# A change to a kernel

A Trainium2 kernel in raw Bass. Each change is traced through the code before it is run; then its result is given, and at the end why.

## The inputs

From the reference program:

~~~python
kernel_name = 'mk_gnn_preln_d4_gnn_r8_776d1c'
~~~

The reference program's inputs, by name, type and shape:

~~~text
x: float32 [12500, 128]
src: int32 [200000]
dst: int32 [200000]
edge_attr_128: float32 [200000, 128]
edge_attr_3: float32 [200000, 3]
edge_type_8: int32 [200000]
edge_weight: float32 [200000]
L0_gnn_bases: float32 [4, 128, 128]
L0_gnn_w_comp: float32 [8, 4]
L1_gnn_W_up0: float32 [32, 32]
L1_gnn_W_up1: float32 [32, 32]
L1_gnn_mlp_w0: float32 [8, 64]
L1_gnn_mlp_b0: float32 [64]
L1_gnn_mlp_w1: float32 [64, 64]
L1_gnn_mlp_b1: float32 [64]
L1_gnn_mlp_w2: float32 [64, 128]
L1_gnn_mlp_b2: float32 [128]
L1_gnn_W_out0: float32 [64, 32]
L1_gnn_W_out1: float32 [64, 32]
L2_gnn_Wl: float32 [128, 128]
L2_gnn_bl: float32 [128]
L2_gnn_W0: float32 [128, 128]
L2_gnn_b0: float32 [128]
L2_gnn_W2: float32 [128, 128]
L2_gnn_b2: float32 [128]
L2_gnn_gamma: float32 [128]
L2_gnn_beta: float32 [128]
L3_gnn_W1: float32 [128, 128]
L3_gnn_b1: float32 [128]
L3_gnn_W2: float32 [128, 128]
L3_gnn_b2: float32 [128]
~~~

## The kernel

This version passes the check below. Parts that the changes do not touch are left out, as marked.

~~~python
import concourse.bass as bass
from concourse import mybir
from contextlib import ExitStack
P = 128
NODES = 12500
EDGES = 200000
FEAT = 128
RELS = 8
BASES = 4
MUL = 32
CENTERS = 8
GT = 8
IG = 4
IT = GT * IG
ITS = -(-EDGES // (P * IT))
GROUPS = ITS * IG
TILES = GROUPS * GT
W = 80
UNITS = 25
NB = 4 * UNITS
NP = NB * P
KV = -(-NP // W)
ADDR_MAX = NP - W
EPS = 1e-5
COPIES = 4
# ... lines 26 to 31 stand in the diff
EARLY = dict(bases=BASES * 128, wcomp=RELS * BASES, w0=128, w0t=128, b2a=128, b2b=128, kvec=KV, iota=128, before=128)
def offsets(table):
    at, out = 0, {}
# ... lines 35 to 38 left out
RES_AT, RES_N = offsets(RES)
EARLY_AT, EARLY_N = offsets(EARLY)
EARLY_FROM = 5120
def gnn_kernel(nc, x, src, dst, srcl, dstl, etype, eweight, radii, evec, rbf, resident, early, out):
    fp32 = mybir.dt.float32
    bf16 = mybir.dt.bfloat16
    i32 = mybir.dt.int32
    ALU = mybir.AluOpType
    ACT = mybir.ActivationFunctionType
    AX = mybir.AxisListType
    MAX = bass.bass_isa.ReduceOp.max
    ds = bass.ds
# ... lines 51 to 57 stand in the diff
    drow_d = nc.dram_tensor("drow_d", [GROUPS, GT * P], i16).ap()
    sidx = nc.dram_tensor("sidx", [ITS, P, IT], i32).ap()
    accs = [nc.dram_tensor(f"acc{c}", [NP, FEAT], fp32).ap() for c in range(COPIES)]
    ctx = ExitStack()
    with ctx:
        def sb(name, shape, dt=fp32):
            return ctx.enter_context(nc.sbuf_tensor(name, shape, dt))
        def sem(name):
            return ctx.enter_context(nc.semaphore(name))
        X = sb("X", [P, NB, FEAT])
        A0 = sb("A0", [P, NP])
        A1 = sb("A1", [P, NP])
        WORK = sb("WORK", [P, 9568])
        R = sb("R", [P, RES_N])
# ... lines 72 to 83 left out
        BANK = [ctx.enter_context(nc.psum_tensor(f"BANK{b}", [P, 512], fp32)) for b in range(8)]
        def res(name, rows=P):
            a, b = RES_AT[name]
            return R[0:rows, a:b]
        def work(at, n, rows=P):
            return WORK[0:rows, at:at + n]
# ... lines 90 to 96 left out
        h1 = work(7424, 512)
        h2 = work(7936, 512)
        emb = work(8448, 512)
        scals = work(8960, 256).rearrange("p (s t m) -> p s t m", s=2, t=4)
# ... lines 101 to 106 stand in the diff
        dst_bits = work(4096 + 2 * TILES, TILES).bitcast(bf16).rearrange("p (k n) -> p k n", k=2)
        rbf_t = A0[:, 0:2048].rearrange("p (s n) -> p s n", s=2)
        srow = A0[:, 2048:3072].bitcast(i16).rearrange("p (s n) -> p s n", s=2)
        drow = A0[:, 3072:4096].bitcast(i16).rearrange("p (s n) -> p s n", s=2)
# ... lines 111 to 119 left out
        hrow = work(1024, 512).rearrange("p (s b f) -> p s b f", s=2, b=2)
        hT = work(1536, 512).rearrange("p (s b f) -> p s b f", s=2, b=2)
        trow = work(2048, 512).rearrange("p (s b f) -> p s b f", s=2, b=2)
        stat = work(2560, 6 * NB).rearrange("p (b c) -> p b c", c=6)
        rstd = work(3160, NB)
        nmr = work(3260, NB)
# ... lines 126 to 128 left out
        t0row = work(6656, 2048).rearrange("p (s n) -> p s n", s=2)
        wall = work(3712, RELS * 128)
        gmin = work(8704, GROUPS)
        base = work(8900, GROUPS)
        dmax = work(9096, 2)
        kcmp = work(9100, KV)
# ... lines 135 to 146 stand in the diff
        part_i = A1[:, 5 * TILES:6 * TILES].bitcast(i32)
        earlier = A1[:, 5 * TILES:6 * TILES]
        sidx_f = A1[:, 6 * TILES:7 * TILES]
        sidx_i = A1[:, 7 * TILES:8 * TILES].bitcast(i32)
        beforeb = A1b[:, 25088:25088 + 128]
        dstl_i = A0[0:LIN, 4 * TILES:4 * TILES + 2048].bitcast(i32)
# ... lines 153 to 169 stand in the diff
        GATHER = (0, 1, 3, 4)
        COUNTED = (0, 3)
        rows_in = {p: [sem(f"rows_in{p}{j}") for j in range(IG)] for p in GATHER}
        idx_in = [sem(f"idx_in{h}") for h in range(2)]
        sel_ready = {p: sem(f"sel_ready{p}") for p in GATHER}
        aggs = {p: sem(f"aggs{p}") for p in GATHER}
# ... lines 176 to 181 stand in the diff
        s_wsel, s_t, s_scal, s_u = (sem(n) for n in ("s_wsel", "s_t", "s_scal", "s_u"))
        emb_pad = sem("emb_pad")
        s_dstl, s_srcl, s_rows16, s_rows_out, s_sidx, s_sidx_out = (
            sem(n) for n in ("s_dstl", "s_srcl", "s_rows16", "s_rows_out", "s_sidx", "s_sidx_out"))
# ... lines 186 to 199 left out
        hrow_ok, turned, ht_ok, made, row_ok = (sem(n) for n in ("hrow_ok", "turned", "ht_ok", "made", "row_ok"))
        made0, row0_a, row0_v = sem("made0"), sem("row0_a"), sem("row0_v")
        normed, affine, keep_ok = sem("normed"), sem("affine"), sem("keep_ok")
        fin = sem("fin")
        row_out = [sem(f"row_out{s}") for s in range(2)]
        carried = sem("carried")
        credits = [(staged, 2), (projected, 2), (added, 2), (hrow_ok, 2), (turned, 2), (ht_ok, 2), (made, 2),
# ... lines 207 to 213 stand in the diff
            eng.wait_ge(s_nr, 1)
            return eng.value_load(NRI[0:1, 0:1], min_val=1, max_val=KV + 1)
        def apart(eng):
# ... lines 217 to 222 stand in the diff
        STAGED = (1, 2, 4, 5)
        HROWS = (0, 1, 2)
        ROWS = (1, 2, 3, 4, 5)
        @block.sync
# ... lines 227 to 250 stand in the diff
                    sp.wait_ge(row0_a, 2 * i + s + 3)
                    sp.wait_ge(row0_v, 2 * i + s + 3)
# ... lines 253 to 268 stand in the diff
                    for s in range(2):
                        sp.wait_ge(row_ok, units_before(k, ROWS) + 2 * i + s + 3)
                        sp.dma_start(view[ds(4 * i + 2 * s, 2)].rearrange("b p f -> p b f"), trow[:, s])\
                          .then_inc(row_out[s], 16)
# ... lines 273 to 280 left out
            def index_pass(p):
                with sp.Fori(0, nr) as r:
                    with sp.Fori(0, ITS) as i:
                        n = r * ITS + i
                        for h in range(2):
                            load_indices(p, h, i, n)
                            for k in range(2 if p == 0 else 0):
                                g = 4 * n + 2 * h + k
# ... lines 289 to 300 stand in the diff
                    load_indices(1, 0, i, n)
                    sp.wait_ge(h1_mm, 4 * n + 1)
                    sp.dma_start(emb[0:64, :], emb_d[ds(i, 1)].rearrange("a q n -> (a q) n")).then_inc(emb_in, 16)
# ... lines 304 to 311 left out
            for acc in accs:
                sp.dma_start(acc.rearrange("(p b) f -> p (b f)", p=P), A0[:, :]).then_inc(zero_out, 16)
            store_rows(2, tabs[2])
            sp.wait_ge(zero_out, 16 * COPIES)
            for s in range(2):
                sp.wait_ge(row_out[s], stored(3))
            sp.dma_start(dsts_i, dst).then_inc(s_dsts, 16)
            with sp.Fori(0, nr) as r:
                sp.wait_ge(moved[2], 2 * r + 1)
                apart(sp)
                with sp.Fori(0, ITS) as i:
                    n = r * ITS + i
                    for j in range(IG):
# ... lines 325 to 335 left out
                        sp.dma_start(drow[0:W, k], drow_d[ds(4 * i + j, 1), :].to_broadcast([W, GT * P])).then_inc(rbf_in[k], 16)
# ... lines 337 to 341 left out
            for c in range(COPIES):
                sp.wait_ge(scat[c], 16 * 2 * GROUPS * nr)
                apart(sp)
            with sp.Fori(0, UNITS) as i:
                for s in range(2):
                    sp.wait_ge(projected, units_before(3, SUMS) + 2 * i + s + 1)
# ... lines 348 to 356 left out
            for s in range(2):
                sp.wait_ge(row_out[s], stored(6))
        @block.gpsimd
        def _(pool):
            pool.wait_ge(s_gmin, 1)
            pool.partition_all_reduce(base, gmin, P, MAX).then_inc(s_gall, 1)
# ... lines 363 to 369 stand in the diff
                    for j in range(IG):
                        if j % 2 == 0:
                            pool.wait_ge(idx_in[j // 2], 16 * (2 * ITS * nr + n + 1))
                        for t in range(GT):
# ... lines 374 to 383 left out
                            pool.indirect_dma_start(accs[c], bass.IndirectOffsetOnAxis(IDX[:, j // 2, col:col + 1], 0),
                                                    ring[:, j, t, :], None, compute_op=ALU.add).then_inc(scat[c], 16)
                with pool.Fori(0, nr) as r:
# ... lines 387 to 389 left out
                    for c in range(COPIES):
                        pool.wait_ge(scat[c], 16 * 2 * GROUPS * (r + 1))
            for p in range(5):
                for s in range(2):
                    pool.wait_ge(row_out[s], stored(p + 1))
# ... lines 395 to 417 left out
                if p == 0:
                    pool.wait_ge(acc_done[0], 2 + GROUPS * nr)
                    apart(pool)
                    pool.wait_ge(s_sidx_out, 16)
                    pool.memset(A1[:, :], 0.0).then_inc(s_zero1, 1)
                if p < 4:
                    pool.wait_ge(staged, 2 + units_before(p + 2, STAGED))
                    pool.memset(A0[:, :], 0.0).then_inc(s_zero0[p + 1], 1)
        @block.scalar
        def _(act):
            act.dma_start(R[:, :], resident).then_inc(s_res, 16)
            act.wait_ge(s_res, 16)
            def root(which):
                act.wait_ge(s_var, which + 1)
                nc.scalar.activation(rstd, var, ACT.Sqrt, bias=res("eps")).then_inc(s_sd, 1)
            def degree_roots(k):
                act.wait_ge(s_deg, k + 1)
                nc.scalar.activation(DEG[:, k], DEG[:, k], ACT.Sqrt).then_inc(s_degr, 1)
            def stage_sums(k):
                halves = (A0, A1) if k == 2 else (A0,)
                with act.Fori(0, UNITS) as i:
                    for s in range(2):
                        u = units_before(k, SUMS) + 2 * i + s
                        act.wait_ge(projected, u + 1)
                        for a, half in enumerate(halves):
                            last = nc.scalar.activation(stage[:, s, a, :], half[:, ds(256 * (2 * i + s), 256)], ACT.Copy)
# ... lines 444 to 469 stand in the diff
            root(1)
            def transposed_rows(k, which):
# ... lines 472 to 486 stand in the diff
            with act.Fori(0, nr) as r:
                with act.Fori(0, ITS) as i:
                    for j in range(IG):
                        g = 4 * (r * ITS + i) + j
                        act.wait_ge(h1_mm, g + 2)
                        act.wait_ge(h2_mm, g + 1)
                        nc.scalar.activation(h1, BANK[0][:, :], ACT.Silu, bias=res("mb0")).then_inc(h1_ok, 1)
                        act.wait_ge(h2_mm, g + 2)
                        act.wait_ge(w_mm, 2 * g + 1)
                        nc.scalar.activation(h2, BANK[1][:, :], ACT.Silu, bias=res("mb1")).then_inc(h2_ok, 1)
            act.wait_ge(acc_done[1], 2 + GROUPS * nr)
# ... lines 498 to 500 left out
            def silu2(m, s):
                act.wait_ge(c_mm, m + 5)
                act.wait_ge(m_mm, m + 1)
                nc.scalar.activation(hs2[:, s], BANK[s][:, :], ACT.Silu, bias=res("cb0")).then_inc(c_ok, 1)
            def copy_m(m, s):
                act.wait_ge(m_mm, m + 3)
                act.wait_ge(msg_ok[1], m + 7)
                nc.scalar.activation(mout[:, s], BANK[2 + s][:, :], ACT.Copy).then_inc(m_cp, 1)
# ... lines 509 to 555 left out
        def _(v):
            done = [0]
            def step(ins):
                done[0] += 1
                ins.then_inc(chain, 1)
                v.wait_ge(chain, done[0])
# ... lines 562 to 573 left out
            v.tensor_reduce(dmax[:, 0:1], DREL[:, :], AX.X, ALU.max).then_inc(s_dmax, 1)
# ... lines 575 to 580 left out
            v.tensor_scalar(NRW[:, :], NRW[:, :], float(W), None, ALU.mult).then_inc(s_nr, 1)
            v.wait_ge(s_dstl, 16)
            lin = dstl_i.rearrange("p (g n) -> p g n", g=2)
            step(v.tensor_reduce(low, lin, AX.X, ALU.min))
            v.tensor_tensor(dstl_s.rearrange("p (g n) -> p g n", g=2), lin,
                            low.unsqueeze(2).to_broadcast([LIN, 2, GT * P]), ALU.subtract).then_inc(s_rows16, 1)
            v.wait_ge(s_srcl, 16)
# ... lines 588 to 594 stand in the diff
            bases = early_w("bases").rearrange("p (b f) -> p b f", b=BASES)
            for rel in range(RELS):
                m = wall[:, 128 * rel:128 * rel + 128]
# ... lines 598 to 618 left out
            v.tensor_scalar(res("woa")[32:64, :], res("woa")[32:64, :], 3.0 ** -0.5, None, ALU.mult).then_inc(s_ew, 1)
            v.wait_ge(s_cmm, 1)
            v.tensor_copy(CW[:, :], BANK[7][:, 0:128]).then_inc(s_cok, 1)
            def finish_stats(which):
                v.wait_ge(stats, LASTU * (which + 1))
                step(v.tensor_tensor(mean, stat[:, :, 1], stat[:, :, 4], ALU.add))
                step(v.tensor_tensor(dif, stat[:, :, 1], stat[:, :, 4], ALU.subtract))
                step(v.tensor_tensor(var, stat[:, :, 2], stat[:, :, 5], ALU.add))
                step(v.tensor_tensor(dif, dif, dif, ALU.mult))
                step(v.tensor_scalar(dif, dif, 0.25, None, ALU.mult))
                v.scalar_tensor_tensor(out=var, in0=var, scalar=1.0 / FEAT, in1=dif, op0=ALU.mult, op1=ALU.add)\
                 .then_inc(s_var, 1)
                v.wait_ge(s_sd, which + 1)
                step(v.reciprocal(rstd, rstd))
                v.scalar_tensor_tensor(out=nmr, in0=mean, scalar=-0.5, in1=rstd, op0=ALU.mult, op1=ALU.mult)\
                 .then_inc(s_norm, 1)
            def row_stats(rows_of, b0):
                for b in range(2):
                    at = ds(b0 + b, 1)
                    last = v.bn_stats(stat[:, at, :].rearrange("p b c -> p (b c)"), rows_of(b))
# ... lines 639 to 685 stand in the diff
                if p == 1:
                    v.wait_ge(aggs[p], 2 * g + 2)
                else:
                    v.wait_ge(aggs[p], g + 3)
                at = sel[:, j % 2]
# ... lines 691 to 697 left out
            def accumulate(p, i, j, g):
                start = v.value_load(ADDR[0:1, ds(4 * i + j, 1)], min_val=0, max_val=ADDR_MAX)
                v.wait_ge(aggs[p], 2 * g + 6 if p == 1 else g + 5)
                v.wait_ge(acc_done[p], g + 2)
                if p == 1:
                    part = A1[:, ds(start, W)]
                    v.tensor_tensor(part, part, BANK[6 + j % 2][:, 0:W], ALU.add)
                part = A0[:, ds(start, W)]
                v.tensor_tensor(part, part, BANK[4 + j % 2][:, 0:W], ALU.add).then_inc(acc_done[p], 1)
            def move_windows(p, r):
                v.wait_ge(sel_ready[p], GROUPS * (r + 1))
                v.tensor_scalar(DREL[:, :], DREL[:, :], float(W), None, ALU.subtract).then_inc(moved[p], 1)
                v.tensor_scalar(ADDR[:, :], ADDR[:, :], float(W), float(ADDR_MAX), ALU.add, ALU.min).then_inc(moved[p], 1)
            def reset_windows(p):
                v.wait_ge(moved[p], 2 * nr + 1)
                step(v.tensor_scalar(DREL[:, :], DREL[:, :], NRW[:, 0:1], None, ALU.add))
                step(v.tensor_copy(ADDR[:, :], ADDR0[:, :]))
            def plain_pass(p):
                deg = DEG[:, COUNTED.index(p)] if p in COUNTED else None
                v.wait_ge(s_zero0[p], 1)
                with v.Fori(0, nr) as r:
                    v.wait_ge(moved[p], 2 * r + 1)
                    apart(v)
                    if p in COUNTED:
                        before = COUNTED.index(p) * nr
                        v.wait_ge(deg_ok, GROUPS * (before + r) + 1)
                        apart(v)
                        v.memset(deg, 0.0).then_inc(deg_zero, 1)
                        v.wait_ge(deg_zero, before + r + 1)
                        apart(v)
                    with v.Fori(0, ITS) as i:
# ... lines 729 to 734 stand in the diff
                                v.wait_ge(hist_mm, c + 1)
                                for k, (at, wide) in enumerate(((0, P), (P, NB))):
                                    last = v.tensor_tensor(oh[:, :, at:at + wide],
# ... lines 738 to 751 left out
                            if p in COUNTED:
                                v.wait_ge(hist_mm, c + 2)
                                v.wait_ge(deg_ok, c + 1)
                                v.tensor_tensor(deg, deg, BANK[6][:, 0:NB], ALU.add).then_inc(deg_ok, 1)
# ... lines 756 to 760 left out
            def sums(k, add):
                with v.Fori(0, UNITS) as i:
                    for s in range(2):
                        u = 2 * i + s
                        v.wait_ge(projected, units_before(k, SUMS) + u + 3)
                        add(u, s)
            def add_to(k, rows, scale):
                def add(u, s):
                    both = rows[:, ds(2 * u, 2), :]
                    v.scalar_tensor_tensor(out=both, in0=BANK[s][:, 0:256].rearrange("p (b f) -> p b f", b=2), scalar=scale,
                                           in1=both, op0=ALU.mult, op1=ALU.add).then_inc(added, 1)
                    v.wait_ge(added, units_before(k, SUMS) + u + 3)
# ... lines 773 to 775 left out
            def clip_degrees(k):
                v.wait_ge(deg_ok, (k + 1) * (GROUPS * nr) + 1)
# ... lines 778 to 781 left out
            v.wait_ge(same0_ok, GROUPS * nr + 2)
# ... lines 783 to 785 left out
            v.tensor_tensor(sidx_i, sidx_f, srcs_i, ALU.add).then_inc(s_sidx, 1)
            clip_degrees(0)
            sums(1, add_to(1, X, 1.0))
            invert_roots(0)
# ... lines 790 to 810 stand in the diff
                w4 = BANK[2 + s][:, :].rearrange("p (t k m) -> p t k m", t=4, k=4)
                rows = ring[:, j, 4 * s:4 * s + 4, :]
                sc = rows[:, :, 0:32]
# ... lines 814 to 820 left out
                v.tensor_tensor(m2, vv, y, ALU.mult).then_inc(s_t, 1)
                v.wait_ge(w_mm, m + 2)
                v.tensor_tensor(scal, w4[:, :, 1], sc, ALU.mult).then_inc(s_scal, 1)
                v.wait_ge(s_t, m + 1)
                v.tensor_tensor(ubuf, m2[:, :, 0], m2[:, :, 1], ALU.add).then_inc(s_u, 1)
                v.tensor_tensor(M[:, :, 0:32], w4[:, :, 0], sc, ALU.mult)
                v.wait_ge(s_u, 2 * m + 1)
                v.tensor_tensor(ubuf, ubuf, m2[:, :, 2], ALU.add).then_inc(s_u, 1)
# ... lines 829 to 832 left out
                v.tensor_tensor(m2, vv, w4[:, :, 2].unsqueeze(2).to_broadcast([P, 4, 3, 32]), ALU.mult).then_inc(msg_ok[0], 1)
            for s in range(2):
                v.wait_ge(row_out[s], stored(2))
            v.memset(emb[64:128, :], 0.0).then_inc(emb_pad, 1)
            v.wait_ge(s_zero0[1], 1)
            v.wait_ge(s_zero1, 1)
# ... lines 839 to 845 stand in the diff
                        if j % 2 == 0:
                            v.wait_ge(y_in[j // 2], 16 * (n + 1))
# ... lines 848 to 857 stand in the diff
            finish_stats(2)
            table_rows(2)
            v.wait_ge(s_dsts, 16)
# ... lines 861 to 877 left out
            with v.Fori(0, nr) as r:
                v.wait_ge(moved[2], 2 * r + 1)
# ... lines 880 to 931 left out
            def conv_rows(k, bias):
                def add(u, s):
# ... lines 934 to 949 left out
            for k, bias in ((4, "gb1"), (5, "gb2")):
# ... lines 951 to 955 left out
                with v.Fori(0, UNITS) as i:
                    for s in range(2):
                        u = 2 * i + s
                        v.wait_ge(projected, units_before(k, SUMS) + u + 3)
                        t, rows = rows_of(u, s)
                        v.wait_ge(row_out[s], stored(k) + 16 * i)
                        if k == 4:
                            v.tensor_tensor(rows, t, DEG[:, 0, ds(2 * u, 2)].unsqueeze(2).to_broadcast([P, 2, FEAT]),
                                            ALU.mult).then_inc(row_ok, 1)
                        else:
                            v.tensor_tensor(rows, t, X[:, ds(2 * u, 2), :], ALU.add).then_inc(row_ok, 1)
        @block.tensor
        def _(pe):
            mm = nc.tensor.matmul
            ident = res("ident")
            pe.wait_ge(s_early, 16)
            mm(BANK[7][:, 0:128], early_w("w0"), early_w("w0t"), start=True, stop=True).then_inc(s_cmm, 1)
# ... lines 973 to 994 stand in the diff
                        n = r * ITS + i
                        for j in range(IG):
                            g = 4 * n + j
# ... lines 998 to 1012 left out
            def project(k):
                with pe.Fori(0, UNITS) as i:
                    for s in range(2):
# ... lines 1016 to 1023 left out
                        pe.wait_ge(staged, units_before(k, STAGED) + 2 * i + s + 3)
                        for b in range(2):
# ... lines 1026 to 1029 left out
                            elif k == 2:
                                mm(to, half, res("woa"), start=True, stop=False)
                                last = mm(to, stage[:, s, 1, 128 * b:128 * b + 128], res("wob"), start=False, stop=True)
                            else:
# ... lines 1034 to 1049 stand in the diff
            def first_hidden(n, j):
                g = 4 * n + j
                if j == 0:
                    pe.wait_ge(emb_in, 16 * (n + 1))
                pe.wait_ge(h1_ok, g + 1)
                mm(BANK[0][:, :], res("ew")[:, 128 * j:128 * j + 128], emb, start=True, stop=True).then_inc(h1_mm, 1)
            def second_hidden(g):
                pe.wait_ge(h1_ok, g + 2)
                pe.wait_ge(h2_ok, g + 1)
                mm(BANK[1][:, :], res("w1b"), h1, start=True, stop=True).then_inc(h2_mm, 1)
# ... lines 1060 to 1083 left out
            with pe.Fori(0, nr) as r:
                def turn1(n, is_last):
                    for j in range(IG):
                        g = 4 * n + j
                        more = j + 1 < IG or not is_last
                        if more:
                            second_hidden(g + 1)
                        for s in range(2):
                            sums1(j, g, s)
                            if more:
                                weights1(g + 1, s)
                            if s == 0 and (j + 2 < IG or not is_last):
                                first_hidden(n + (j + 2) // IG, (j + 2) % IG)
# ... lines 1097 to 1165 left out
def _laid_out(inputs):
# ... lines 1167 to 1175 left out
    src = edges(a["src"].astype(np.int32), NODES).reshape(ITS, IT, P).transpose(0, 2, 1)
    dst = edges(a["dst"].astype(np.int32), NODES).T
    srcl = edges(a["src"].astype(np.int32), NODES).reshape(LIN, 2 * GT * P)
    dstl = edges(a["dst"].astype(np.int32), NODES).reshape(LIN, 2 * GT * P)
# ... lines 1180 to 1189 stand in the diff
    def put(name, value, rows=slice(None)):
        lo, hi = RES_AT[name]
        res[rows, lo:hi] = value
# ... lines 1193 to 1231 left out
    def put_early(name, value):
        lo, hi = EARLY_AT[name]
# ... lines 1234 to 1259 left out
~~~

## The check

Each version is built for the chip and then run in the instruction-level simulator with its race detector on. The run must end, and the outputs must be finite and agree with the reference within bounds. A version can fail by a data race, a semaphore race, a deadlock, NaN or inf, wrong values, a read of memory that it has not written, or a refusal by the build. The simulator fills memory that was never written with NaN and refuses most reads of bytes that still belong to an earlier tile.

## Change 1, to the kernel above

~~~diff
--- before.py
+++ after.py
@@ -26,6 +26,7 @@
 SPARE = NP - P
 LIN = GROUPS // 2
 LASTU = 2 * UNITS
+X_PARTS = ((0, 24), (24, 52), (52, 76), (76, NB))
 RES = dict(wup=128, woa=128, wob=128, ew=IG * 128, w1b=128, w2p=256, w2t=128, wlt=128,
            bl=128, gamma=128, beta=128, g1=128, g2=128, gb1=128, gb2=128,
            ident=128, mb0=1, mb1=1, cb0=1, ncen=1, rowm=3, rowno=1, eps=1)
@@ -51,7 +52,7 @@
     tab0 = nc.dram_tensor("tab0", [NP * RELS, FEAT], fp32).ap()
     tabs = [tab0] + [nc.dram_tensor(f"tab{p}", [NP, FEAT], fp32).ap() for p in range(1, 5)]
     idx0 = nc.dram_tensor("idx0", [ITS, P, IT], i32).ap()
-    emb_d = nc.dram_tensor("emb_d", [2 * UNITS, 64, 512], fp32).ap()
+    emb_d = nc.dram_tensor("emb_d", [ITS, 64, 512], fp32).ap()
     y_d = nc.dram_tensor("y_d", [ITS, P, 3 * IT], fp32).ap()
     i16 = mybir.dt.int16
     srow_d = nc.dram_tensor("srow_d", [GROUPS, GT * P], i16).ap()
@@ -101,6 +102,11 @@
         ubufs = work(9216, 256).rearrange("p (s t m) -> p s t m", s=2, t=4)
         ybuf = work(9472, 96).rearrange("p (h t c) -> p h t c", h=2, c=3)
         srow0 = work(7200, 1024).bitcast(i16).rearrange("p (s n) -> p s n", s=2)
+        rbuf = work(6400, 512, 64)
+        ebuf = work(8736, 512, 64)
+        vbuf = work(9248, 3 * IT).rearrange("p (t c) -> p t c", c=3)
+        vsq = work(9248 + 3 * IT, 3 * IT).rearrange("p (t c) -> p t c", c=3)
+        vlen = work(9248 + 6 * IT, IT)
         same0 = work(8224, 512).bitcast(bf16).rearrange("p (t e) -> p t e", t=GT)
         dsts_i = work(4096, TILES).bitcast(i32)
         dpart_i = work(4096 + TILES, TILES).bitcast(i32)
@@ -135,12 +141,8 @@
         b2f = work(9264, 128)
         A1b = A1[:, :].bitcast(bf16)
         dst_i = A0[:, 0:TILES].bitcast(i32)
-        src_i = A0[:, TILES:2 * TILES].bitcast(i32)
         typ_i = A0[:, 2 * TILES:3 * TILES].bitcast(i32)
         idx_i = A0[:, 3 * TILES:4 * TILES].bitcast(i32)
-        vec = A1[:, 0:3 * TILES].rearrange("p (t c) -> p t c", c=3)
-        vsq = A1[:, 3 * TILES:6 * TILES].rearrange("p (t c) -> p t c", c=3)
-        vlen = A1[:, 6 * TILES:7 * TILES]
         ew_t = A1[:, 0:TILES]
         src_bits = A1b[:, 2 * TILES:4 * TILES].rearrange("p (k n) -> p k n", k=2)
         srcs_i = A1[:, 3 * TILES:4 * TILES].bitcast(i32)
@@ -153,17 +155,16 @@
         srcl_i = A0[0:LIN, 4 * TILES + 2048:4 * TILES + 4096].bitcast(i32)
         low = A0[0:LIN, 4 * TILES + 4096:4 * TILES + 4098]
         dstl_s = A0[0:LIN, 11000:11000 + 1024].bitcast(i16)
-        srcl_s = X[0:LIN, 90:98, :].rearrange("p b f -> p (b f)").bitcast(i16)
+        srcl_s = A1[0:LIN, 6 * TILES:6 * TILES + 1024].bitcast(i16)
         s_res = sem("s_res")
         s_early = sem("s_early")
         s_x = [sem(f"s_x{c}") for c in range(4)]
         s_dst, s_src, s_typ = sem("s_dst"), sem("s_src"), sem("s_typ")
-        s_vec, s_rad, s_ewt, s_srcs, s_dsts = (sem(n) for n in ("s_vec", "s_rad", "s_ewt", "s_srcs", "s_dsts"))
-        s_idxc, s_idx0, s_ystored, s_emb = (sem(n) for n in ("s_idxc", "s_idx0", "s_ystored", "s_emb"))
+        s_ewt, s_dsts = sem("s_ewt"), sem("s_dsts")
+        s_idxc, s_idx0 = sem("s_idxc"), sem("s_idx0")
         chain = sem("chain")
         s_gmin, s_gall, s_dmax, s_dall, s_nr = (sem(n) for n in ("s_gmin", "s_gall", "s_dmax", "s_dall", "s_nr"))
-        s_cmm, s_cok, s_wall, s_ysum, s_ysq, s_y = (sem(n) for n in ("s_cmm", "s_cok", "s_wall", "s_ysum", "s_ysq", "s_y"))
-        s_clip, s_sq, s_exp, s_embok, s_ew = (sem(n) for n in ("s_clip", "s_sq", "s_exp", "s_embok", "s_ew"))
+        s_cmm, s_cok, s_ew = sem("s_cmm"), sem("s_cok"), sem("s_ew")
         s_zero0 = [sem(f"s_zero0{p}") for p in range(5)]
         s_zero1 = sem("s_zero1")
         s_deg, s_degr = sem("s_deg"), sem("s_degr")
@@ -176,6 +177,10 @@
         acc_done = {p: sem(f"acc_done{p}") for p in GATHER}
         moved = [sem(f"moved{p}") for p in range(5)]
         oh_ready, hist_mm, deg_ok, deg_zero = (sem(n) for n in ("oh_ready", "hist_mm", "deg_ok", "deg_zero"))
+        vec_in, y_step, len_ok, root_ok, y_ok, y_out = (
+            sem(n) for n in ("vec_in", "y_step", "len_ok", "root_ok", "y_ok", "y_out"))
+        rad_in, clip_ok, square_ok, exp_ok, emb_ok, emb_out = (
+            sem(n) for n in ("rad_in", "clip_ok", "square_ok", "exp_ok", "emb_ok", "emb_out"))
         emb_in = sem("emb_in")
         y_in = [sem(f"y_in{h}") for h in range(2)]
         h1_mm, h1_ok, h2_mm, h2_ok, w_mm = (sem(n) for n in ("h1_mm", "h1_ok", "h2_mm", "h2_ok", "w_mm"))
@@ -207,7 +212,7 @@
                    (row_ok, 2), (made0, 3), (row0_a, 2), (row0_v, 2), (hist_mm, 1), (deg_ok, 1),
                    (h1_mm, 1), (h1_ok, 1), (h2_mm, 1), (h2_ok, 1), (w_mm, 1), (c_mm, 4), (c_ok, 2), (m_mm, 2),
                    (same0_ok, 2), (rows_mm, 4), (same_ok, 3), (m_cp, 2), (comb_mm, 4), (scat_ok, 2), (ring_free, IG - 1)]
-        credits += [(s, 1) for s in moved + row_out]
+        credits += [(s, 1) for s in moved + row_out + [y_out, emb_out, emb_ok]]
         credits += [(s, 4) for s in aggs.values()] + [(s, 2) for s in acc_done.values()] + [(s, 8) for s in msg_ok]
         block = ctx.enter_context(nc.Block())
         def rounds(eng):
@@ -217,6 +222,15 @@
             eng.sem_inc(carried, 1)
         def stored(k):
             return 1 + (16 * (NB // 2 + UNITS * (k - 1)) if k else 0)
+        def one_ahead(eng, first, second):
+            first(0, 0)
+            with eng.Fori(0, UNITS - 1) as i:
+                for s in range(2):
+                    first(2 * i + s + 1, 1 - s)
+                    second(2 * i + s, s)
+            first(LASTU - 1, 1)
+            second(LASTU - 2, 0)
+            second(LASTU - 1, 1)
         def units_before(k, stages):
             return LASTU * sum(1 for j in stages if j < k)
         SUMS = (1, 2, 3, 4, 5)
@@ -227,24 +241,18 @@
         def _(sp):
             sp.dma_start(dst_i, dst).then_inc(s_dst, 16)
             sp.dma_start(work(EARLY_FROM, EARLY_N), early).then_inc(s_early, 16)
-            for c in range(3):
-                sp.dma_start(X[:, 25 * c:25 * c + 25, :], x[25 * c:25 * c + 25].rearrange("b p f -> p b f"))\
-                  .then_inc(s_x[c], 16)
-            sp.dma_start(src_i.rearrange("p (i t) -> p i t", t=IT), src.rearrange("i p t -> p i t")).then_inc(s_src, 16)
-            sp.dma_start(typ_i, etype).then_inc(s_typ, 16)
-            sp.dma_start(A1[:, 0:3 * TILES], evec).then_inc(s_vec, 16)
+            for c, (lo, hi) in enumerate(X_PARTS):
+                sp.dma_start(X[:, lo:hi, :], x[lo:hi].rearrange("b p f -> p b f")).then_inc(s_x[c], 16)
             sp.dma_start(dstl_i, dstl).then_inc(s_dstl, 16)
             sp.dma_start(srcl_i, srcl).then_inc(s_srcl, 16)
+            sp.dma_start(srcs_i.rearrange("p (i t) -> p i t", t=IT), src.rearrange("i p t -> p i t")).then_inc(s_src, 16)
+            sp.dma_start(typ_i, etype).then_inc(s_typ, 16)
+            sp.dma_start(ew_t, eweight).then_inc(s_ewt, 16)
             sp.wait_ge(s_rows16, 2)
             sp.dma_start(drow_d.rearrange("(p g) n -> p (g n)", g=2), dstl_s).then_inc(s_rows_out, 16)
             sp.dma_start(srow_d.rearrange("(p g) n -> p (g n)", g=2), srcl_s).then_inc(s_rows_out, 16)
-            sp.wait_ge(s_rows_out, 32)
-            sp.dma_start(X[:, 75:100, :], x[75:100].rearrange("b p f -> p b f")).then_inc(s_x[3], 16)
             sp.wait_ge(s_idxc, 1)
             sp.dma_start(idx0.rearrange("i p t -> p i t"), idx_i.rearrange("p (i t) -> p i t", t=IT)).then_inc(s_idx0, 16)
-            sp.wait_ge(s_idx0, 16)
-            sp.wait_ge(s_nr, 1)
-            sp.dma_start(A0[:, :], radii).then_inc(s_rad, 16)
             tab0_v = tab0.rearrange("(b p r) f -> b p (r f)", p=P, r=RELS)
             with sp.Fori(0, NB // 2) as i:
                 for s in range(2):
@@ -253,16 +261,6 @@
                     sp.dma_start(tab0_v[ds(2 * i + s, 1)].rearrange("b p f -> (b p) f"), t0row[:, s])\
                       .then_inc(row_out[s], 16)
             nr = rounds(sp)
-            sp.wait_ge(s_y, 1)
-            sp.dma_start(y_d.rearrange("i p t -> p i t"), A1[:, 0:3 * TILES].rearrange("p (i t) -> p i t", t=3 * IT))\
-              .then_inc(s_ystored, 16)
-            sp.wait_ge(s_embok, 1)
-            for h in range(2):
-                sp.dma_start(emb_d[UNITS * h:UNITS * (h + 1)].rearrange("i q n -> q i n"),
-                             A1[64 * h:64 * h + 64, :].rearrange("q (i n) -> q i n", n=512)).then_inc(s_emb, 16)
-            sp.wait_ge(s_emb, 32)
-            sp.dma_start(ew_t, eweight).then_inc(s_ewt, 16)
-            sp.dma_start(srcs_i.rearrange("p (i t) -> p i t", t=IT), src.rearrange("i p t -> p i t")).then_inc(s_srcs, 16)
             def store_rows(k, table):
                 view = table.rearrange("(b p) f -> b p f", p=P)
                 with sp.Fori(0, UNITS) as i:
@@ -289,12 +287,32 @@
                                 sp.wait_ge(same0_ok, g + 1)
                                 sp.dma_start(srow0[:, k], srow_d[ds(4 * i + 2 * h + k, 1), :].to_broadcast([P, GT * P]))\
                                   .then_inc(srow0_in[k], 16)
+                            if p == 0 and h == 0:
+                                sp.wait_ge(y_out, 16 * n + 1)
+                                sp.dma_start(vbuf.rearrange("p t c -> p (t c)"), evec[:, ds(3 * IT * i, 3 * IT)])\
+                                  .then_inc(vec_in, 16)
+                                sp.wait_ge(emb_ok, n + 1)
+                                sp.dma_start(rbuf, radii[ds(i, 1)].rearrange("a q n -> (a q) n")).then_inc(rad_in, 16)
+                        if p == 0:
+                            sp.wait_ge(y_ok, n + 1)
+                            sp.dma_start(y_d[ds(i, 1)].rearrange("a p t -> (a p) t"), vbuf.rearrange("p t c -> p (t c)"))\
+                              .then_inc(y_out, 16)
+                            sp.wait_ge(emb_ok, n + 2)
+                            sp.dma_start(emb_d[ds(i, 1)].rearrange("a q n -> (a q) n"), ebuf).then_inc(emb_out, 16)
+            for s in range(2):
+                sp.wait_ge(row_out[s], stored(1))
+            sp.wait_ge(s_idx0, 16)
+            sp.wait_ge(s_rows_out, 32)
             index_pass(0)
             sp.wait_ge(s_sidx, 1)
             sp.dma_start(sidx.rearrange("i p t -> p i t"), sidx_i.rearrange("p (i t) -> p i t", t=IT)).then_inc(s_sidx_out, 16)
             store_rows(1, tabs[1])
             for s in range(2):
                 sp.wait_ge(row_out[s], stored(2))
+            sp.wait_ge(y_out, 16 * ITS * nr + 1)
+            apart(sp)
+            sp.wait_ge(emb_out, 16 * ITS * nr + 1)
+            apart(sp)
             with sp.Fori(0, nr) as r:
                 with sp.Fori(0, ITS) as i:
                     n = r * ITS + i
@@ -363,7 +381,8 @@
             pool.wait_ge(s_dmax, 1)
             pool.partition_all_reduce(dmax[:, 1:2], dmax[:, 0:1], P, MAX).then_inc(s_dall, 1)
             nr = rounds(pool)
-            pool.wait_ge(s_embok, 1)
+            pool.wait_ge(s_idx0, 16)
+            pool.wait_ge(s_rows_out, 32)
             pool.memset(A0[:, :], 0.0).then_inc(s_zero0[0], 1)
             def scatter_pass():
                 def turn2(n, is_first):
@@ -444,26 +463,30 @@
                         last.then_inc(staged, 1)
             root(0)
             act.wait_ge(s_norm, 1)
-            with act.Fori(0, UNITS) as i:
-                for s in range(2):
-                    u = 2 * i + s
-                    act.wait_ge(turned, u + 1)
-                    for b in range(2):
-                        at = ds(2 * u + b, 1)
-                        last = nc.scalar.activation(hrow[:, s, b, :], X[:, at, :].rearrange("p b f -> p (b f)"), ACT.Relu,
-                                                    bias=nmr[:, at], scale=rstd[:, at])
-                    last.then_inc(hrow_ok, 1)
-                    for b in range(2):
-                        act.wait_ge(made0, 2 * u + b + 4)
-                        act.wait_ge(row_out[b], stored(0) + 16 * u)
-                        nc.scalar.activation(t0row[:, b, 0:512], BANK[4 + 2 * b][:, :], ACT.Copy).then_inc(row0_a, 1)
+            def h_rows(k, u, s):
+                act.wait_ge(turned, units_before(k, HROWS) + u + 1)
+                for b in range(2):
+                    at = ds(2 * u + b, 1)
+                    last = nc.scalar.activation(hrow[:, s, b, :], X[:, at, :].rearrange("p b f -> p (b f)"), ACT.Relu,
+                                                bias=nmr[:, at], scale=rstd[:, at])
+                last.then_inc(hrow_ok, 1)
+            def half_rows0(u, s):
+                for b in range(2):
+                    act.wait_ge(made0, 2 * u + b + 4)
+                    act.wait_ge(row_out[b], stored(0) + 16 * u)
+                    nc.scalar.activation(t0row[:, b, 0:512], BANK[4 + 2 * b][:, :], ACT.Copy).then_inc(row0_a, 1)
+            one_ahead(act, lambda u, s: h_rows(0, u, s), half_rows0)
             nr = rounds(act)
-            act.wait_ge(s_ysum, 1)
-            nc.scalar.activation(vlen, vlen, ACT.Sqrt).then_inc(s_ysq, 1)
-            act.wait_ge(s_clip, 1)
-            nc.scalar.activation(A1[:, :], A1[:, :], ACT.Square, bias=res("ncen"), scale=float(CENTERS - 1)).then_inc(s_sq, 1)
-            act.wait_ge(s_sq, 1)
-            nc.scalar.activation(A1[:, :], A1[:, :], ACT.Exp, scale=-0.5).then_inc(s_exp, 1)
+            with act.Fori(0, nr) as r:
+                with act.Fori(0, ITS) as i:
+                    n = r * ITS + i
+                    act.wait_ge(len_ok, n + 1)
+                    nc.scalar.activation(vlen, vlen, ACT.Sqrt).then_inc(root_ok, 1)
+                    act.wait_ge(clip_ok, n + 1)
+                    nc.scalar.activation(ebuf, ebuf, ACT.Square, bias=res("ncen", 64), scale=float(CENTERS - 1))\
+                      .then_inc(square_ok, 1)
+                    act.wait_ge(square_ok, n + 1)
+                    nc.scalar.activation(ebuf, ebuf, ACT.Exp, scale=-0.5).then_inc(exp_ok, 1)
             act.wait_ge(acc_done[0], 2 + GROUPS * nr)
             stage_sums(1)
             degree_roots(0)
@@ -472,15 +495,9 @@
                 act.wait_ge(s_norm, which + 1)
                 with act.Fori(0, UNITS) as i:
                     for s in range(2):
-                        u = units_before(k, HROWS) + 2 * i + s
-                        act.wait_ge(turned, u + 1)
-                        for b in range(2):
-                            at = ds(2 * (2 * i + s) + b, 1)
-                            last = nc.scalar.activation(hrow[:, s, b, :], X[:, at, :].rearrange("p b f -> p (b f)"),
-                                                        ACT.Relu, bias=nmr[:, at], scale=rstd[:, at])
-                        last.then_inc(hrow_ok, 1)
+                        h_rows(k, 2 * i + s, s)
                         if k == 2:
-                            act.wait_ge(hrow_ok, u + 3)
+                            act.wait_ge(hrow_ok, units_before(k, HROWS) + 2 * i + s + 3)
                             nc.scalar.activation(A1[:, ds(256 * (2 * i + s), 256)],
                                                  hrow[:, s].rearrange("p b f -> p (b f)"), ACT.Copy).then_inc(keep_ok, 1)
             transposed_rows(1, 1)
@@ -588,7 +605,7 @@
             v.tensor_copy(srcl_s, srcl_i).then_inc(s_rows16, 1)
             v.wait_ge(s_src, 16)
             v.wait_ge(s_typ, 16)
-            v.scalar_tensor_tensor(out=idx_i, in0=src_i, scalar=float(RELS), in1=typ_i, op0=ALU.mult, op1=ALU.add)\
+            v.scalar_tensor_tensor(out=idx_i, in0=srcs_i, scalar=float(RELS), in1=typ_i, op0=ALU.mult, op1=ALU.add)\
              .then_inc(s_idxc, 1)
             v.wait_ge(s_nr, 1)
             nr = rounds(v)
@@ -639,47 +656,56 @@
                 last.then_inc(stats, 1)
             def x_block(c):
                 return X[:, ds(c, 1), :].rearrange("p b f -> p (b f)")
-            for c in range(4):
-                v.wait_ge(s_x[c], 16)
-            with v.Fori(0, UNITS) as i:
-                for s in range(2):
-                    c = 2 * (2 * i + s)
-                    row_stats(lambda b: x_block(c + b), c)
-            finish_stats(0)
-            with v.Fori(0, UNITS) as i:
-                for s in range(2):
-                    u = 2 * i + s
-                    v.wait_ge(turned, u + 3)
-                    v.wait_ge(made0, 2 * u + 1)
-                    v.tensor_copy(hT[:, s].rearrange("p b f -> p (b f)"), BANK[2 + s][:, 0:256]).then_inc(ht_ok, 1)
-                    for b in range(2):
-                        v.wait_ge(made0, 2 * u + b + 4)
-                        v.wait_ge(row_out[b], stored(0) + 16 * u)
-                        v.tensor_copy(t0row[:, b, 512:1024], BANK[5 + 2 * b][:, :]).then_inc(row0_v, 1)
-            v.wait_ge(s_vec, 16)
-            step(v.tensor_tensor(vsq, vec, vec, ALU.mult))
-            step(v.tensor_reduce(vlen, vsq, AX.X, ALU.add))
-            v.tensor_scalar(vlen, vlen, 1.3e-35, None, ALU.max).then_inc(s_ysum, 1)
-            v.wait_ge(s_ysq, 1)
-            step(v.tensor_scalar(vlen, vlen, 1e-12, None, ALU.add))
-            step(v.reciprocal(vlen, vlen))
-            step(v.tensor_scalar(vlen, vlen, 3.0 ** 0.5, None, ALU.mult))
-            v.tensor_tensor(vec, vec, vlen.unsqueeze(2).to_broadcast([P, TILES, 3]), ALU.mult).then_inc(s_y, 1)
-            v.wait_ge(s_rad, 16)
-            v.wait_ge(s_ystored, 16)
-            v.tensor_scalar(A1[:, :], A0[:, :], 0.0, 1.0, ALU.max, ALU.min).then_inc(s_clip, 1)
-            v.wait_ge(s_exp, 1)
-            v.scalar_tensor_tensor(out=A1[:, :], in0=A0[:, :], scalar=1.0, in1=A1[:, :], op0=ALU.is_le, op1=ALU.mult)\
-             .then_inc(s_embok, 1)
             def split_bits(ints, part, bits):
                 step(v.tensor_scalar(part, ints, P - 1, None, ALU.bitwise_and))
                 step(v.tensor_copy(bits[:, 0], part))
                 step(v.tensor_scalar(part, ints, 7, None, ALU.logical_shift_right))
                 step(v.tensor_copy(bits[:, 1], part))
-            v.wait_ge(s_srcs, 16)
             split_bits(srcs_i, part_i, src_bits)
             step(v.tensor_copy(beforeb, early_w("before")))
+            for c, (lo, hi) in enumerate(X_PARTS):
+                v.wait_ge(s_x[c], 16)
+                with v.Fori(lo // 4, hi // 4) as i:
+                    for s in range(2):
+                        c = 2 * (2 * i + s)
+                        row_stats(lambda b: x_block(c + b), c)
+            finish_stats(0)
+            def turned_rows(k, u, s):
+                v.wait_ge(turned, units_before(k, HROWS) + u + 3)
+                if k == 0:
+                    v.wait_ge(made0, 2 * u + 1)
+                else:
+                    v.wait_ge(made, units_before(k, (1, 2)) + u + 1)
+                v.tensor_copy(hT[:, s].rearrange("p b f -> p (b f)"), BANK[2 + s][:, 0:256]).then_inc(ht_ok, 1)
+            def half_rows0(u, s):
+                for b in range(2):
+                    v.wait_ge(made0, 2 * u + b + 4)
+                    v.wait_ge(row_out[b], stored(0) + 16 * u)
+                    v.tensor_copy(t0row[:, b, 512:1024], BANK[5 + 2 * b][:, :]).then_inc(row0_v, 1)
+            one_ahead(v, lambda u, s: turned_rows(0, u, s), half_rows0)
             v.wait_ge(s_ewt, 16)
+            def begin_edges(i, n):
+                v.wait_ge(vec_in, 16 * (n + 1))
+                v.tensor_tensor(vsq, vbuf, vbuf, ALU.mult).then_inc(y_step, 1)
+                v.wait_ge(y_step, 4 * n + 1)
+                v.tensor_reduce(vlen, vsq, AX.X, ALU.add).then_inc(y_step, 1)
+                v.wait_ge(y_step, 4 * n + 2)
+                v.tensor_scalar(vlen, vlen, 1.3e-35, None, ALU.max).then_inc(len_ok, 1)
+                v.wait_ge(rad_in, 16 * (n + 1))
+                v.wait_ge(emb_out, 16 * n + 1)
+                v.tensor_scalar(ebuf, rbuf, 0.0, 1.0, ALU.max, ALU.min).then_inc(clip_ok, 1)
+            def finish_edges(i, n):
+                v.wait_ge(root_ok, n + 1)
+                v.tensor_scalar(vlen, vlen, 1e-12, None, ALU.add).then_inc(y_step, 1)
+                v.wait_ge(y_step, 4 * n + 3)
+                v.reciprocal(vlen, vlen).then_inc(y_step, 1)
+                v.wait_ge(y_step, 4 * n + 4)
+                v.scalar_tensor_tensor(out=vbuf, in0=vbuf, scalar=3.0 ** 0.5,
+                                       in1=vlen.unsqueeze(2).to_broadcast([P, IT, 3]), op0=ALU.mult, op1=ALU.mult)\
+                 .then_inc(y_ok, 1)
+                v.wait_ge(exp_ok, n + 1)
+                v.scalar_tensor_tensor(out=ebuf, in0=rbuf, scalar=1.0, in1=ebuf, op0=ALU.is_le, op1=ALU.mult)\
+                 .then_inc(emb_ok, 1)
             def group_tiles(array, i, j):
                 return array[:, ds(GT * (4 * i + j), GT)]
             def select(p, i, j, g):
@@ -729,6 +755,10 @@
                         n = r * ITS + i
                         for j in range(IG):
                             g = 4 * n + j
+                            if p == 0 and j == 1:
+                                begin_edges(i, n)
+                            if p == 0 and j == 3:
+                                finish_edges(i, n)
                             if p in COUNTED:
                                 bits = src_bits if p == 0 else dst_bits
                                 c = COUNTED.index(p) * GROUPS * nr + g
@@ -790,21 +820,16 @@
             finish_stats(1)
             A1r = A1[:, :].rearrange("p (b f) -> p b f", f=FEAT)
             def table_rows(k):
-                with v.Fori(0, UNITS) as i:
-                    for s in range(2):
-                        u = units_before(k, HROWS) + 2 * i + s
-                        w = units_before(k, (1, 2)) + 2 * i + s
-                        v.wait_ge(turned, u + 3)
-                        v.wait_ge(made, w + 1)
-                        v.tensor_copy(hT[:, s].rearrange("p b f -> p (b f)"), BANK[2 + s][:, 0:256]).then_inc(ht_ok, 1)
-                        v.wait_ge(made, w + 3)
-                        v.wait_ge(row_out[s], stored(k) + 16 * i)
-                        made_v = BANK[4 + s][:, 0:256].rearrange("p (b f) -> p b f", b=2)
-                        if k == 1:
-                            ins = v.tensor_scalar(trow[:, s], made_v, float(MUL) ** -0.5, None, ALU.mult)
-                        else:
-                            ins = v.tensor_tensor(trow[:, s], made_v, res("bl").unsqueeze(1).to_broadcast([P, 2, FEAT]), ALU.add)
-                        ins.then_inc(row_ok, 1)
+                def made_rows(u, s):
+                    v.wait_ge(made, units_before(k, (1, 2)) + u + 3)
+                    v.wait_ge(row_out[s], stored(k) + 8 * (u - s))
+                    made_v = BANK[4 + s][:, 0:256].rearrange("p (b f) -> p b f", b=2)
+                    if k == 1:
+                        ins = v.tensor_scalar(trow[:, s], made_v, float(MUL) ** -0.5, None, ALU.mult)
+                    else:
+                        ins = v.tensor_tensor(trow[:, s], made_v, res("bl").unsqueeze(1).to_broadcast([P, 2, FEAT]), ALU.add)
+                    ins.then_inc(row_ok, 1)
+                one_ahead(v, lambda u, s: turned_rows(k, u, s), made_rows)
             table_rows(1)
             def messages1(i, j, s, m):
                 h, t0 = j // 2, GT * (j % 2) + 4 * s
@@ -839,7 +864,7 @@
             with v.Fori(0, nr) as r:
                 v.wait_ge(moved[1], 2 * r + 1)
                 apart(v)
-                with v.Fori(0, ITS) as i:
+                def turn1(i, is_first):
                     n = r * ITS + i
                     for j in range(IG):
                         g = 4 * n + j
@@ -848,10 +873,13 @@
                         select(1, i, j, g)
                         v.wait_ge(rows_in[1][j], 16 * GT * (n + 1))
                         messages1(i, j, 0, 2 * g)
-                        if j:
+                        if j or not is_first:
                             accumulate(1, i, j - 1, g - 1)
                         messages1(i, j, 1, 2 * g + 1)
-                    accumulate(1, i, IG - 1, 4 * n + IG - 1)
+                turn1(0, True)
+                with v.Fori(0, ITS - 1) as i:
+                    turn1(i + 1, False)
+                accumulate(1, ITS - 1, IG - 1, (r + 1) * GROUPS - 1)
                 move_windows(1, r)
             reset_windows(1)
             sums(2, add_to(2, X, 1.0 / (8.0 * 16.0)))
@@ -973,22 +1001,21 @@
             nr = rounds(pe)
             pe.wait_ge(s_res, 16)
             pe.wait_ge(s_cok, 1)
-            def turn(k, s, u):
+            def turn(k, u, s):
+                u = units_before(k, HROWS) + u
                 pe.wait_ge(hrow_ok, u + 3)
                 pe.wait_ge(ht_ok, u + 1)
                 for b in range(2):
                     last = nc.tensor.transpose(BANK[2 + s][:, 128 * b:128 * b + 128], hrow[:, s, b, :], ident)
                 last.then_inc(turned, 1)
-            with pe.Fori(0, UNITS) as i:
-                for s in range(2):
-                    u = 2 * i + s
-                    turn(0, s, u)
-                    pe.wait_ge(ht_ok, u + 3)
-                    for b in range(2):
-                        pe.wait_ge(row0_a, 2 * u + b + 1)
-                        pe.wait_ge(row0_v, 2 * u + b + 1)
-                        mm(BANK[4 + 2 * b][:, :], hT[:, s, b, :], wall[:, 0:512], start=True, stop=True)
-                        mm(BANK[5 + 2 * b][:, :], hT[:, s, b, :], wall[:, 512:1024], start=True, stop=True).then_inc(made0, 1)
+            def relations(u, s):
+                pe.wait_ge(ht_ok, u + 3)
+                for b in range(2):
+                    pe.wait_ge(row0_a, 2 * u + b + 1)
+                    pe.wait_ge(row0_v, 2 * u + b + 1)
+                    mm(BANK[4 + 2 * b][:, :], hT[:, s, b, :], wall[:, 0:512], start=True, stop=True)
+                    mm(BANK[5 + 2 * b][:, :], hT[:, s, b, :], wall[:, 512:1024], start=True, stop=True).then_inc(made0, 1)
+            one_ahead(pe, lambda u, s: turn(0, u, s), relations)
             def plain_pass(p):
                 with pe.Fori(0, nr) as r:
                     with pe.Fori(0, ITS) as i:
@@ -1034,16 +1061,13 @@
                                 last = mm(to, half, res("g1" if k == 4 else "g2"), start=True, stop=True)
                         last.then_inc(projected, 1)
             def table(k, weights):
-                with pe.Fori(0, UNITS) as i:
-                    for s in range(2):
-                        u = units_before(k, HROWS) + 2 * i + s
-                        w = units_before(k, (1, 2)) + 2 * i + s
-                        turn(k, s, u)
-                        pe.wait_ge(ht_ok, u + 3)
-                        pe.wait_ge(row_ok, units_before(k, ROWS) + 2 * i + s + 1)
-                        for b in range(2):
-                            last = mm(BANK[4 + s][:, 128 * b:128 * b + 128], hT[:, s, b, :], weights, start=True, stop=True)
-                        last.then_inc(made, 1)
+                def product(u, s):
+                    pe.wait_ge(ht_ok, units_before(k, HROWS) + u + 3)
+                    pe.wait_ge(row_ok, units_before(k, ROWS) + u + 1)
+                    for b in range(2):
+                        last = mm(BANK[4 + s][:, 128 * b:128 * b + 128], hT[:, s, b, :], weights, start=True, stop=True)
+                    last.then_inc(made, 1)
+                one_ahead(pe, lambda u, s: turn(k, u, s), product)
             plain_pass(0)
             project(1)
             table(1, res("wup"))
@@ -1180,10 +1204,9 @@
     etype = edges(a["edge_type_8"].astype(np.int32), 0).T
     eweight = edges(a["edge_weight"], 0).T
     evec = edges(a["edge_attr_3"], 0).transpose(1, 0, 2).reshape(P, 3 * TILES)
-    rad = np.zeros((2 * UNITS, IG, 2, 512), np.float32)
+    rad = np.zeros((ITS, 2 * IG, 512), np.float32)
     rad.reshape(-1)[:EDGES] = a["edge_weight"]
-    rad = rad.reshape(2, UNITS, IG, 2, 512).transpose(0, 2, 3, 1, 4).reshape(2 * IG * 2, UNITS * 512)
-    radii = np.repeat(rad, CENTERS, axis=0)
+    radii = np.repeat(rad, CENTERS, axis=1)
     rbf = edges(a["edge_attr_128"], 0).reshape(GROUPS, GT * P, FEAT).transpose(0, 2, 1)
     res = np.zeros((P, RES_N), np.float32)
     early = np.zeros((P, EARLY_N), np.float32)
~~~

### Trace

1. Hunks in order.
- `X_PARTS` is new.
- `emb_d` shrinks to `[ITS, 64, 512]`.
- New WORK views: `rbuf` 6400..6912, `ebuf` 8736..9248 (both rows 0..63), `vbuf` 9248..9344, `vsq` to 9440, `vlen` to 9472.
- `src_i` and the A1 views `vec/vsq/vlen` go; `srcl_s` moves from X to A1[0:98, 9408:10432].
- About a dozen semaphores are swapped; `y_out, emb_out, emb_ok` get credit 1.
- `one_ahead` is added.
- sync reorders loads and streams edge vectors and radii per `i` of pass 0.
- gpsimd's A0 memset waits `s_idx0`, `s_rows_out`.
- scalar, vector and tensor use `one_ahead` for row tables.
- vector gets `begin_edges`/`finish_edges`, and pass 1's last `accumulate` of a turn moves into the next turn.
- The host lays `rad` out by ITS.

2. Constants: ITS = 49, GROUPS = 196, TILES = 1568, LASTU = 50, LIN = 98, nr from data.

3. `one_ahead`: `first(0,0)`; i=0 gives first(1,1), second(0,0), first(2,0), second(1,1); i=23 gives first(47,1), second(46,0), first(48,0), second(47,1); the tail gives first(49,1), second(48,0), second(49,1). Each unit occurs once, with s = u mod 2.

4. Does the order deadlock for table 0? The tensor engine runs turn(u+1) before relations(u). `pe.wait_ge(ht_ok, u + 1)` with credit 2 asks, for turn(2), that one copy (unit 0) be done; the vector engine does T0, T1, H0, so T0 is done first. T1 needs `turned` 4, that is two transposes, and turn(1) precedes relations(0). T2 needs `made0` 5, credit 3, so both products of unit 0, which precede turn(3). Scalar h(2) needs `turned` 3, one transpose. Its half_rows0(0) needs `made0` 4 and 5, so one and two products. At u = 49 the same offsets hold: turn(49) needs 48 copies. Nothing waits on a later item of its own chain.

5. Are slots and banks safe there? hrow slot s is rewritten after `turned` covers u-2, hT slot s after `made0` covers u-2, BANK[2+s] after `ht_ok` covers u-2. While the vector engine reads BANK[2], the transposes go to BANK[3]. Banks 4 and 6 are read by scalar, 5 and 7 by vector, and relations waits for both row counters. No shared bank.

6. Tables 1 and 2: `stored(k) + 8 * (u - s)`. For u=2i+s it is 16i; the tail gives 8·48 = 384 for u=48 and u=49, which is 16·24. `made` u+3 with credit 2 is u+1 products, and `row_ok` u+1 frees the bank of u-2. `turn` adds `units_before` inside, and `product` adds it separately. Scalar's plain loop produces h_rows in the same unit order.

7. X statistics: loops 0..6, 6..13, 13..19, 19..25 cover blocks 0..23, 24..51, 52..75, 76..99, each after its own load. The `c` in the lambda is rebound and used at once. `stats` still reaches 50. srcl_s no longer sits in X, so the last part may load freely.

8. Is the early A1 use disjoint? ew_t 0..1568, src_bits 1568..3136, srcs_i 4704..6272, part_i 7840..9408, srcl_s 9408..10432, beforeb 12544..12608. They do not overlap. sidx_f shares srcl_s's columns; the vector engine enters pass 0 after `s_zero0[0]`, which gpsimd raises after `pool.wait_ge(s_rows_out, 32)`. So the store's reads are finished. split_bits follows the `s_src` wait, and `beforeb` is copied before any table row.

9. Can gpsimd zero A0 too early? idx_i and dstl_s have been read out under its two waits. dst_i and typ_i are read by vector instructions that precede the increment of `s_idxc`, as far as printed. dstl_i and srcl_i feed `s_rows16`. Closed.

10. New WORK views against earlier data. rbuf covers part of `early` (5120..6592: iota and before) and of t0row; ebuf and vbuf cover gmin, base, kcmp, b2f. The sync engine enters index_pass(0) after `sp.wait_ge(row_out[s], stored(1))`, 801 = 1 + 16·50, every t0row store. Those stores follow all vector and tensor setup. srow0 (7200..8224) and same0 (8224..8736) touch neither rbuf nor ebuf. Views in omitted lines cannot be checked; but in a later counted pass dpart_i and dst_bits already occupy 5664..8800.

11. Streaming by hand. n=0: sync sees y_out 1 (credit), loads vbuf; emb_ok 1 (credit), loads rbuf. Vector at j=1 sees vec_in 16, y_step goes 1, 2, then len_ok 1; rad_in 16, emb_out 1, clip_ok 1. Scalar: root_ok 1, square_ok 1, exp_ok 1. Vector at j=3: y_step 3, 4, y_ok 1, emb_ok 2. Sync stores y on y_ok 1 and emb on emb_ok 2. n=1: y_out 17 guards vbuf, emb_ok 2 guards rbuf, emb_out 17 guards ebuf. n=48 repeats with 769. Credits aside, every semaphore has one incrementing stream, and the next DMA on each starts only after the former's full count was waited on.

12. Could sync block vector? At n it issues srow0 for 4n, 4n+1, then vec and rad, then 4n+2 and 4n+3, the last needing same0_ok 4n+4, credit 2, so groups through 4n+1. Group 4n+1 needs begin_edges, whose loads were issued already. y_ok comes at the top of j=3, before vector could need anything of n+1. No cycle.

13. Same-engine reads: vsq→reduce, reduce→max, add→reciprocal→product are separated by y_step; Square→Exp by square_ok. `res("ncen", 64)` starts at partition 0 like ebuf. Values: product √3·v/len is unchanged, clip, mask `is_le` and factor unchanged. Padding's squared length is floored at 1.3e-35 and 1e-12 is added after the root, so finite.

14. Hand-over to pass 1: emb (8448..8960), scals and ubufs overlie ebuf and vbuf. Sync waits y_out and emb_out at 16·49·nr+1 before the loads. Vector waits `y_in` before messages1; its emb memset is rows 64..127, ebuf rows 0..63. DRAM read-after-write is covered as well.

15. Host: 49·4096 = 200704 holds 200000; (ITS, 8, 512) repeated over CENTERS gives row = (ig, half, centre), the former order.

16. Pass 1 accumulate at j=0: j-1 = -1, `ds(4*i - 1)` is the previous turn's group 3; -1 % 2 = 1 selects BANK[7] and BANK[5], as j=3 does. g-1 = 4n-1. For g=4: messages(4,0) needs weights issued after sums of group 3's first half; accumulate(3) needs 2·3+6-4 = 8 sums, groups 0..3, which follow messages(3,1). PE's order already crosses turns this way. The last one, (r+1)·196-1, runs before `move_windows` changes ADDR. Whether omitted loads for j=0 wait on acc_done of group 4n-1 is not printed; no printed line does.

17. Weighing: no fault was found. The riskiest new access is the rbuf load over the setup and t0row bytes, closed by `sp.wait_ge(row_out[s], stored(1))`. What remains is hidden views or waits. The forecast is a pass.

Verdict before the run: it passes the check (chance of passing: 82 in 100).

### Result

The version failed with a data race.

~~~text
PsumBankConflict: PSUM bank conflict (core 0): PE WRITE(BANK6) and the earlier Activation READ(BANK6) both use PSUM bank 6, partitions 0-31, and nothing orders them: the earlier instruction is Activation instruction #202 and engine PE is only synchronized with Activation instructions through #200.
Prior Instruction I-2032 : ACT Activation wait:S[row_out1]>=785 out=[dt.float32@WORK_set+7680:[[9568, 128], [1, 512]]] in=[dt.float32@BANK6_set:[[512, 128], [1, 512]], 0, 1, 0] func=ActivationFunctionType.Copy  update:S[row0_a]++1
Current Instruction I-6777 :  PE Matmult wait:S[deg_ok]>=R[PE_tmp_6773] out=[dt.float32@BANK6_set:[[512, 128], [1, 100]]] in=[dt.bfloat16@WORK_set+10880:[[19136, 128], [1, 100]], dt.bfloat16@WORK_set+10752:[[19136, 128], [1, 128]]] start_tensor_calc=True stop_tensor_calc=False tile_size=(128, 128) tile_position=(0, 0) 
~~~

## Trying a fix

The message sets a PE histogram matmul, whose printed wait is on `deg_ok`, against Activation #202, the copy out of BANK6 for u = 49, b = 1: its `row_out` wait is 1 + 16*49 = 785. In `relations`, the last `row0_a` wait is 2*49 + 1 + 1 = 100; with credit 2 it counts 98 copies, through #200. The final copies, from BANK4 and BANK6, stay uncovered. Before the change, vector waited for `s_ysq`, raised by scalar after its copies, before pass 0 began. Replacing that one-time edge work with streaming, and `s_embok` at gpsimd with two store waits, removed this order. PE must wait for all 100 copies before pass 0. A wait after `relations` covers BANK4 as well; BANK5 and BANK7 are read by vector, which later feeds pass 0 itself.

~~~diff
--- before.py
+++ after.py
@@ -1017,4 +1017,5 @@
                     mm(BANK[5 + 2 * b][:, :], hT[:, s, b, :], wall[:, 512:1024], start=True, stop=True).then_inc(made0, 1)
             one_ahead(pe, lambda u, s: turn(0, u, s), relations)
+            pe.wait_ge(row0_a, 2 * LASTU + 2)
             def plain_pass(p):
                 with pe.Fori(0, nr) as r:
~~~

The count ends at 2 + 100 = 102, so the wait covers both final scalar reads before any pass 0 matmul. Scalar's last copy needs `made0` 103, credit 3 plus 100 products, all issued before the wait, and row stores that sync completes without pass 0. Thus no cycle arises, and no space is used. The remaining risk is a later fault in the streamed edges or pass 1 that this one hid; the printed waits there look sufficient. Chance of passing: 83 in 100.

The patched version passed the check.

The run confirms that waiting for all 100 scalar copies clears the conflict; the patched version was not run on a chip. The patch cures the fault. The last copy is the one out of BANK6, so the wait asks for no copy beyond those the first histogram must follow, and streaming and `one_ahead` stay. That vector's feeding of pass 0 covers BANK5 and BANK7 rests on left-out waits, likely on `oh_ready`; no run tested it alone.

## Why change 1 failed

A semaphore wait orders only the increments it counts, and credits use up part of that count, so a credited wait can leave the newest ones out. By the PSUM page of the Trainium skill, a TensorE write overlapping a ScalarE read in one bank and quadrant raises PSUM_COLLISION, and the reader mostly gets wrong data. Beside `s_ysq`, the starting kernel had `v.wait_ge(s_exp, 1)` before pass 0; vector likely passed that order on through `oh_ready`.

The trace in hindsight. Step 5 ended with "relations waits for both row counters. No shared bank." That holds only inside the table loop. It did not ask who writes BANK6 next.

The printed `v.tensor_tensor(deg, deg, BANK[6][:, 0:NB], ALU.add)` shows that the histogram uses BANK6, and the credit `(row0_a, 2)` shows that two copies can be outstanding when the loop ends.

Step 9 examined gpsimd's new waits only for the bytes of A0. No step listed what vector's removed `v.wait_ge(s_ysq, 1)` and `v.wait_ge(s_exp, 1)` had also ordered. Steps 10 and 14 checked hand-overs of WORK and DRAM, not of PSUM. Step 17 then forecast a pass and named the `rbuf` load as the riskiest new access, and both judgements were wrong.

Step 10's `stored(1)` does wait for stores that follow every scalar copy, but it holds the sync queue. Nothing printed makes the first histogram, built from `src_bits`, wait for that queue.

To carry over. When a change removes a wait between two phases, list every engine it had ordered, and check each PSUM bank the next phase accesses against the last accesses by other engines in the phase before, and each buffer likewise where one of the two accesses writes, subtracting credits from the final wait.
